# A change to a kernel

A Trainium2 kernel in raw Bass. Each change is traced through the code before it is run; then its result is given, and at the end why.

## The inputs

From the reference program:

~~~python
kernel_name = 'mk_perceiver_d2_seqx_r4_9baca3'
~~~

The reference program's inputs, by name, type and shape:

~~~text
x: float32 [1, 128, 256]
ctx_1024: float32 [1, 12544, 256]
mask_BxSxS2_bf1: bool [1, 128, 12544]
L0_xattn_Wq: float32 [256, 256]
L0_xattn_Wkv: float32 [256, 512]
L0_xattn_Wo: float32 [256, 256]
L0_attn_Wq: float32 [256, 768]
L0_attn_Wk: float32 [256, 768]
L0_attn_Wv: float32 [256, 1536]
L0_attn_Wg: float32 [256, 1536]
L0_attn_Wo: float32 [1536, 256]
L0_attn_conv_q: float32 [768, 4]
L0_attn_conv_k: float32 [768, 4]
L0_attn_conv_v: float32 [1536, 4]
L0_attn_Wgk: float32 [256, 12]
L0_attn_Wb: float32 [256, 12]
L0_attn_b_b: float32 [12]
L0_attn_A_log: float32 [12]
L0_attn_dt_bias: float32 [12]
L0_attn_g_norm_weight: float32 [128]
L0_ffn_router_w: float32 [8, 256]
L0_ffn_router_b: float32 [8]
L0_ffn_expert_w: float32 [8, 256, 256]
L0_ffn_expert_b: float32 [8, 256]
L1_xattn_Wq: float32 [256, 256]
L1_xattn_bq: float32 [256]
L1_xattn_Wk: float32 [256, 256]
L1_xattn_bk: float32 [256]
L1_xattn_Wv: float32 [256, 256]
L1_xattn_bv: float32 [256]
L1_attn_Wqkv: float32 [768, 256]
L1_attn_Wout: float32 [256, 256]
L1_attn_Wgate: float32 [256, 256]
L1_attn_bgate: float32 [256]
L1_attn_decay_param: float32 [16]
L1_ffn_Wg: float32 [256, 8]
L1_ffn_bg: float32 [8]
L1_ffn_We: float32 [8, 256, 256]
L1_ffn_be: float32 [8, 256]
~~~

## The kernel

This version passes the check below. Parts that the changes do not touch are left out, as marked.

~~~python
from contextlib import ExitStack
import concourse.bass as bass
from concourse import mybir
F32 = mybir.dt.float32
BF16 = mybir.dt.bfloat16
U8 = mybir.dt.uint8
ALU = mybir.AluOpType
ACT = mybir.ActivationFunctionType
AX = mybir.AxisListType
P = 128
D = 256
DC = D // P
M = 12544
# ... lines 14 to 19 left out
NCH = M // CH
# ... lines 21 to 25 left out
S0 = D0 ** -0.5
H1, D1 = 16, 16
S1 = D1 ** -0.5
# ... lines 29 to 34 left out
VW = H1 * (D1 + 1) + D1 - 1
NH, DK, DV = 12, 64, 128
# ... lines 37 to 45 left out
HL, DL = 16, 16
def build(nc, a, out):
# ... lines 48 to 50 left out
    def S(name):
        if name not in sems:
            sems[name] = nc.alloc_semaphore(name)
        return sems[name]
# ... lines 55 to 64 left out
    def nth(name):
        counts[name] = counts.get(name, 0) + 1
        return counts[name]
# ... lines 68 to 79 left out
    with ctx:
        psum = ctx.enter_context(nc.psum_tensor("bank", [P, 8, 512], F32))
        bank = [psum[:, i, :] for i in range(8)]
# ... lines 83 to 144 left out
        def load_later_weights(eng, part):
# ... lines 146 to 150 left out
            elif part == 1:
                get(Wc[:, :, 2 * KB * P:], wcols(a["L0_attn_Wv"]))
            elif part == 2:
                get(Wg[:], wcols(a["L0_attn_Wg"]))
            elif part == 3:
                get(Wo[:], wcols(a["L0_attn_Wo"], NH))
            elif part == 4:
                get(Wgb[:, :, 0:NH], wcols(a["L0_attn_Wgk"]))
                get(Wgb[:, :, NH:], wcols(a["L0_attn_Wb"]))
            elif part == 5:
# ... lines 161 to 163 left out
            elif part == 6:
# ... lines 165 to 210 left out
        PE0 = (
            "p0", "p1", "p2", "p3", "p4", "p5", "p6", "K0", "K1", "R", "K2", "K3", "S0", "S1", "J0", "S2", "S3", "V0", "J1", "S4", "S5",
            "V1", "S6", "S7", "V2", "J2", "V3", "V4", "J3", "V5", "V6")
        LAST0 = (
            "p0", "p1", "p2", "p3", "p4", "p5", "p6", "X0", "X1", "R", "X2", "P0", "P1", "P2", "X3", "X4", "P3", "X5", "X6", "P4", "P5", "P6")
        ACT0 = (
            "O", "K0", "K1", "K2", "K3", "J0", "V0", "J1", "V1", "V2", "J2", "V3", "E0", "V4", "E1", "J3", "E2", "V5", "E3", "V6", "F0")
        DVE0 = (
            ("T0", "T1", "T2", "T3", "Y") + tuple(f"A{i}" for i in range(6)) + ("Z", "S0", "S1", "A6", "A7", "S2", "S3", "A8", "A9", "A10",
             "S4", "S5", "A11", "S6", "S7", "M0", "A12", "A13", "A14", "A15"))
        SIDE0 = tuple(op for op in PE0 if op[0] in "KSJV")
        PRO0 = SIDE0[0:6] + ("S2", "S3", "W0", "J0") + SIDE0[9:]
        assert sorted(PRO0) == sorted(SIDE0 + ("W0",))
        KVO = tuple(op for op in SIDE0 if op[0] in "KJV")
# ... lines 225 to 239 left out
        def turn_context(dve, k, c, s, n):
# ... lines 241 to 243 left out
            if k == 0 and some(NKV * c):
                if turned_context(c) is ctxT0:
                    dve.wait_ge(S("kv0"), NKV * c)
                elif turned_context(c) is ctxL:
# ... lines 248 to 264 left out
        def first_gpsimd(pool):
# ... lines 266 to 269 left out
            pool.affine_select(out=ident[:], in_=ident[:], compare_op=ALU.not_equal, fill=1.0, base=0,
                                          pattern=[[-1, P]], channel_multiplier=1).then_inc(S("ident"), 1)
# ... lines 272 to 276 left out
            pool.memset(v[:, :, 0:H1 * (D1 + 1)].rearrange("p t (h d) -> p t h d", h=H1)[:, :, :, D1],
                        1.0).then_inc(S("v1_ones"), 1)
            pool.memset(v[:, :, H1 * (D1 + 1):], 0.0).then_inc(S("v1_ones"), 1)
        def first_vector(dve):
# ... lines 281 to 285 left out
            dve.tensor_scalar(q0[:].rearrange("p b q -> p (b q)"), bank[OB][:, 0:D], S0, None,
# ... lines 287 to 303 left out
        def kv_bank(op, s):
            return KV[(s + KVO.index(op)) % 2]
        def kv_done(op, c):
            return NKV * c + KVO.index(op) + 1
# ... lines 308 to 315 left out
        with nc.Block() as block:
            @block.gpsimd
            def _(pool):
# ... lines 319 to 325 left out
                pool.affine_select(out=tri[:], in_=tri[:], compare_op=ALU.is_ge, fill=0.0, base=0,
                                              pattern=[[1, P]], channel_multiplier=-1).then_inc(S("tri"), 1)
# ... lines 328 to 330 left out
                pool.affine_select(out=below[:], in_=below[:], compare_op=ALU.is_gt, fill=0.0, base=0,
                                              pattern=[[-1, P]], channel_multiplier=1).then_inc(S("below"), 1)
# ... lines 333 to 335 left out
                for n, z in enumerate(LEVELS[:-1]):
# ... lines 337 to 342 left out
                    pool.affine_select(out=v, in_=v, compare_op=ALU.is_ge, fill=0.0, base=first,
                                                  pattern=[[-2 * z, nb], [0, z]], channel_multiplier=1).then_inc(S("masks"), 1)
                    pool.wait_ge(S("masks"), nth("masks"))
                    pool.affine_select(out=v, in_=v, compare_op=ALU.is_ge, fill=0.0, base=z - 1 - first,
                                                  pattern=[[2 * z, nb], [0, z]], channel_multiplier=-1).then_inc(S("masks"), 1)
# ... lines 348 to 418 left out
            def _(pe):
                first_tensor(pe)
                def kv_free(op, c):
                    i = KVO.index(op)
                    if some(NKV * c + i - 1):
                        pe.wait_ge(S("kvread0"), NKV * c + i - 1)
                def side(op, c, s, n):
# ... lines 426 to 436 left out
                    elif op[0] == "W":
# ... lines 438 to 443 left out
                    elif op[0] == "J":
# ... lines 445 to 452 left out
                    elif op[0] == "S":
# ... lines 454 to 463 left out
                    elif op[0] == "V":
# ... lines 465 to 481 left out
                def copied(pe, t):
                    if t in BYDVE:
                        pe.wait_ge(S("pTv0"), BYDVE.index(t) + 1)
# ... lines 485 to 508 left out
                def step(c, s, n, plan=PE0):
                    for op in plan:
# ... lines 511 to 513 left out
                        elif op[0] == "P":
                            values(c, s, k)
                        elif op[0] in "pR":
                            if isinstance(c, int) and c == 0:
                                continue
                            if op[0] == "R":
# ... lines 520 to 527 left out
            def _(dve):
                first_vector(dve)
                def side(op, c, s, n):
# ... lines 531 to 533 left out
                    elif op[0] == "S":
# ... lines 535 to 548 left out
                    elif op[0] == "W":
# ... lines 550 to 557 left out
                    elif op[0] == "M":
# ... lines 559 to 602 left out
                def step(c, s, n):
                    first = isinstance(c, int) and c == 0
                    for op in DVE0:
                        if op[0] == "A":
                            turn_exps(c, s, op)
                        elif op == "Z":
                            if not first:
                                rescale(c - 1, 1 - s)
                        elif op == "Y":
# ... lines 612 to 623 left out
            def _(act):
                first_scalar(act)
                def side(op, c, s, n):
# ... lines 627 to 634 left out
                    elif op[0] == "W":
                        act.wait_ge(S("WT1_psum"), 1)
                        act.copy(WTq[:].rearrange("p k o -> p (k o)"), bank[OB]).then_inc(S("WT1"), 1)
                    elif op[0] == "J":
# ... lines 639 to 646 left out
                    elif op[0] == "V":
# ... lines 648 to 660 left out
                        act.copy(v1s[:, s, k, 0:H1 * (D1 + 1)].rearrange("p (h d) -> p h d", h=H1)[:, :, 0:D1],
                                 bank[kv_bank(op, s)][:, D:2 * D].rearrange("p (h d) -> p h d", h=H1)
                                 ).then_inc(S("kvread0"), 1)
                    elif op[0] == "E":
                        exps(c, s, 0, k)
                    elif op[0] == "F":
# ... lines 667 to 718 left out
        R = sb(gd, "R", [P, NH, P])
# ... lines 720 to 730 left out
        oh = R
# ... lines 732 to 748 left out
        with nc.Block() as block:
# ... lines 750 to 790 left out
            def _(dve):
# ... lines 792 to 828 left out
                dve.tensor_tensor(R[:], bc(tri[:], 1, [P, NH, P]), bc(gk[:], 2, [P, NH, P]), ALU.mult).then_inc(S("R"), 1)
# ... lines 830 to 917 left out
            def _(act):
# ... lines 919 to 952 left out
                def take_mid(t, n):
                    b, o = MIDBANK[t]
                    act.wait_ge(S("v1mid_psum"), t + n)
                    act.copy(v1s[:, 0, t:t + n, 0:H1 * (D1 + 1)].rearrange("p t (h d) -> p t h d", h=H1)[:, :, :, 0:D1],
                             bank[b][:, o:o + n * D].rearrange("p (t h d) -> p t h d", t=n, h=H1)).then_inc(S("v1mid"), n)
# ... lines 958 to 1026 left out
            def _(pe):
# ... lines 1028 to 1097 left out
                pe.wait_ge(S("R"), 1)
                for g in range(NG):
                    if g == 2:
                        pe.wait_ge(S("v1mid"), CT)
                    pe.matmul(bank[DB[g]][:], below[:], R[:, hb(g)].rearrange("p h t -> p (h t)"), start=True,
# ... lines 1103 to 1194 left out
        def experts(tag, router, router_rows, router_bias, expert_bias, top, last, loads=None, clears=None, turned=None):
# ... lines 1196 to 1303 left out
            def mixture_vector(dve):
# ... lines 1305 to 1314 left out
                for r in range(top):
# ... lines 1316 to 1321 left out
                    dve.tensor_scalar(eq[:], lg[:], best[:, 0:1], None, ALU.is_ge).then_inc(S(n("step")), 1)
# ... lines 1323 to 1327 left out
                    dve.tensor_scalar(pick[:], eq[:], best[:, 0:1], None, ALU.is_ge).then_inc(S(n("step")), 1)
# ... lines 1329 to 1336 left out
                dve.tensor_tensor(wt[:], ex[:], chosen[:], ALU.mult).then_inc(S(n("step")), 1)
                dve.wait_ge(S(n("step")), nth(n("step")))
                dve.tensor_reduce(total[:], ex[:] if top == 1 else wt[:], AX.X, ALU.add).then_inc(S(n("step")), 1)
                dve.wait_ge(S(n("step")), nth(n("step")))
                dve.reciprocal(total[:], total[:]).then_inc(S(n("step")), 1)
                dve.wait_ge(S(n("step")), nth(n("step")))
                dve.tensor_scalar(wt[:], wt[:], total[:, 0:1], None, ALU.mult).then_inc(S(n("wt")), 1)
                dve.wait_ge(S(n("wt")), nth(n("wt")))
                for e in range(E):
                    dve.wait_ge(S(n("y")), e // 2 + 1)
                    dve.scalar_tensor_tensor(out=xres[:], in0=bank[(5, 6, 7, 0)[e // 2]][:, (e % 2) * D:(e % 2 + 1) * D],
                                                 scalar=wt[:, e:e + 1], in1=xres[:], op0=ALU.mult, op1=ALU.add).then_inc(S(n("step")), 1)
                    dve.wait_ge(S(n("step")), nth(n("step")))
                dve.wait_ge(S(n("bias_psum")), 1)
                dve.tensor_tensor(xres[:], xres[:], bank[2][:, 0:D], ALU.add).then_inc(S(n("x")), 1)
                dve.wait_ge(S(n("x")), nth(n("x")))
            return mo, mixture_sync, mixture_gpsimd, mixture_tensor, mixture_scalar, mixture_vector
        lw = ExitStack()
        lraw = sb(lw, "lraw", [P, 10, D])
        lT = sb(lw, "lT", [P, DC, 10, P])
        dec = sb(lw, "dec", [P, DC])
        bg = sb(lw, "bg", [P, DC])
        blk16 = sb(lw, "blk16", [P, P])
        xb = ExitStack()
        acc1 = sb(xb, "acc1", [P, H1, D1 + 1])
        bv1 = sb(xb, "bv1", [P, D])
        rd1 = sb(xb, "rd1", [P, H1])
        o1 = sb(xb, "o1", [P, D])
        l1 = ExitStack()
        R1, PR = 3, 8
        qrows = sb(l1, "qrows", [KONES, 2, H1, P], BF16)
        krows = [sb(l1, f"krows{half}", [KONES, R1, H1, HW[half]], BF16) for half in range(2)]
        v1 = sb(l1, "v1", [P, R1, CT, VW])
        mx1 = sb(l1, "mx1", [P, 2, H1])
        run1 = sb(l1, "run1", [P, 2, H1])
        dm1 = sb(l1, "dm1", [P, 2, H1])
        f1 = sb(l1, "f1", [P, 2, H1])
        HP = 32
        neg1 = sb(l1, "neg1", [P, H1])
        n31 = sb(l1, "n31", [P, 3, HP], BF16)
        n3T1 = sb(l1, "n3T1", [3 * HP, 2, P], BF16)
        p1 = sb(l1, "p1", [P, PR, GH * P])
        ots1 = sb(l1, "ots1", [P, GH * P])
        HB = P // D1
        pickhome = v1[:, 2].rearrange("p t w -> p (t w)")[:, 0:3 * HB * KROWS // 2]
        picks = pickhome.bitcast(BF16).rearrange("p (l k r) -> p l k r", l=HB, k=3)
        q3 = sb(l1, "q3", [P, 3, DC, P], BF16)
        qf = sb(l1, "qf", [P, DC, P])
        def gather(sp, c, half):
            sp.dma_start(krows[half][0:KROWS, c % R1].rearrange("r h m -> r (h m)"),
                         kscr[half][c].rearrange("j (d h) b m -> (j d) (h b m)", d=D1)
                         ).then_inc(S(f"krows{half}_{c % R1}"), 16)
        def fetch_values(sp, c):
            sp.dma_start(v1[:, c % R1].rearrange("p t w -> p (t w)"),
                         vscr[c].rearrange("p t w -> p (t w)")).then_inc(S(f"v1_{c % R1}"), 16)
        def l1_loads(sp):
            o = (0, 6, 8, 10)
            for k, name in enumerate(("L1_attn_Wqkv", "L1_attn_Wout", "L1_attn_Wgate")):
                sp.dma_start(lraw[:, o[k]:o[k + 1]], wcols(a[name], o[k + 1] - o[k])).then_inc(S("lraw_in"), 16)
            dp = a["L1_attn_decay_param"].rearrange("(c h) -> c h", c=DC)
            for c in range(DC):
                sp.dma_start(dec[:, c:c + 1], dp[c].unsqueeze(1).to_broadcast([HL // DC, DL]).unsqueeze(2)
                             ).then_inc(S("dec_in"), 16)
            sp.dma_start(bg[:], a["L1_attn_bgate"].rearrange("(c p) -> p c", c=DC),
                         allow_slow_non_contiguous=True).then_inc(S("bg_in"), 16)
            sp.dma_start(bv1[:], a["L1_xattn_bv"].partition_broadcast(P)).then_inc(S("bv1_in"), 16)
            gather(sp, 0, 0)
            gather(sp, 0, 1)
            fetch_values(sp, 0)
        def l1_clears(pool):
            pool.memset(n31[:], 0.0).then_inc(S("n31_zero"), 1)
            pool.memset(acc1[:], 0.0).then_inc(S("acc1"), 1)
            pool.memset(run1[:], LOWEST).then_inc(S("run1_lowest"), 1)
            value_ones(pool, 1)
        def value_ones(pool, r):
            pool.memset(v1[:, r, :, 0:H1 * (D1 + 1)].rearrange("p t (h d) -> p t h d", h=H1)[:, :, :, D1],
                        1.0).then_inc(S("v1late_ones"), 1)
            pool.memset(v1[:, r, :, H1 * (D1 + 1):], 0.0).then_inc(S("v1late_ones"), 1)
        renew(("ew0_in",))
        v1late = v1[:, 1:3].rearrange("p r t w -> p (r t) w")
# ... lines 1417 to 1426 stand in the diff
        SM1, ST1, OT1 = (0, 2), (4, 5, 6), 7
# ... lines 1428 to 1442 stand in the diff
                    if c > 0:
                        yield "R", c - 1, 0
                elif op == "M":
                    if c + 1 < NCH:
                        yield "M", c + 1, 0
                else:
                    h = int(op[1:])
# ... lines 1450 to 1456 stand in the diff
            return SM1[SMPOS[op] % 2]
        def krow(h):
            return h % (P // D1) * DC + h // (P // D1)
        def second_sync(sp):
            def rows(c):
                sp.wait_ge(S("n3T1"), c + 1)
                for k in range(3):
                    sp.dma_start(qrows[KROWS + k:KROWS + k + 1, c % 2],
                                 n3T1[k * HP:k * HP + H1, c % 2, :]).then_inc(S(f"mrow1_{c % 2}"), 16)
            def late_weights(sp, part):
                if part == 0:
                    sp.dma_start(ew[:], a["L1_ffn_We"].rearrange("e (c p) d -> p (e c) d", p=P)).then_inc(S("moe1ew_in"), 16)
            gather(sp, 1, 0)
            gather(sp, 1, 1)
            sp.wait_ge(S("qpicked"), NPICK)
            sp.dma_start(qrows[0:KROWS, 1], qrows[0:KROWS, 0]).then_inc(S("qrows_copy"), 16)
            def store_late(r):
                sp.wait_ge(S("v1late"), r * CT)
                sp.dma_start(vscr[LATES[r - 1]].rearrange("p t w -> p (t w)"),
                             v1[:, r].rearrange("p t w -> p (t w)")).then_inc(S(f"vscr_late{r}"), 16)
            store_late(1)
            rows(0)
            gather(sp, 2, 0)
            gather(sp, 2, 1)
            store_late(2)
            for r in (1, 2):
                sp.wait_ge(S(f"vscr_late{r}"), 16)
                fetch_values(sp, r)
            for c in range(NCH):
                if R1 <= c + 2 < NCH:
                    sp.wait_ge(S("st1"), UNITS * c)
                    gather(sp, c + 2, 1)
                    sp.wait_ge(S("pv1"), UNITS * c)
                    fetch_values(sp, c + 2)
                if c + 1 < NCH:
                    rows(c + 1)
                if c + 3 < NCH:
                    sp.wait_ge(S("st1"), UNITS * c + HT[0] * 4)
                    gather(sp, c + 3, 0)
                else:
                    late_weights(sp, c + 3 - NCH)
        def make_picks(pool):
            pool.wait_ge(S("moe0wt"), 1)
            pool.memset(pickhome, 0.0).then_inc(S("picks"), 1)
            pool.wait_ge(S("picks"), 1)
            for j in range(NJ):
                pool.tensor_copy(picks[:, :, Q_TERM[j], j * D1:(j + 1) * D1],
                                 identb[:].rearrange("p (l d) -> p l d", d=D1)).then_inc(S("picks"), 1)
        def second_gpsimd(pool):
            def maximum(c):
                s = c % 2
                pool.wait_ge(S("run1"), c + 1)
                pool.tensor_scalar(neg1[:], run1[:, s], -1.0, None, ALU.mult).then_inc(S("maxstep1"), 1)
                if some(c):
                    pool.wait_ge(S("mt1"), c)
                pool.tensor_scalar(n31[:, 0, 0:H1], run1[:, s], -1.0, None, ALU.mult).then_inc(S("maxstep1"), 1)
                if some(c - 1):
                    pool.wait_ge(S("f1"), c - 1)
                pool.tensor_tensor(dm1[:, s], run1[:, 1 - s], run1[:, s], ALU.subtract).then_inc(S("dm1"), 1)
                pool.wait_ge(S("maxstep1"), 4 * c + 2)
                pool.tensor_tensor(neg1[:], neg1[:], n31[:, 0, 0:H1], ALU.subtract).then_inc(S("maxstep1"), 1)
                pool.wait_ge(S("maxstep1"), 4 * c + 3)
                pool.tensor_copy(n31[:, 1, 0:H1], neg1[:]).then_inc(S("maxstep1"), 1)
                pool.wait_ge(S("maxstep1"), 4 * c + 4)
                pool.tensor_tensor(n31[:, 2, 0:H1], neg1[:], n31[:, 1, 0:H1], ALU.subtract).then_inc(S("n31"), 1)
            def rescale(c):
# ... lines 1523 to 1528 stand in the diff
            value_ones(pool, 2)
            pool.wait_ge(S("v1late_ones"), 4)
            pool.wait_ge(S("q3"), 3)
            for half in range(2):
# ... lines 1533 to 1550 stand in the diff
                i = SMPOS[op] - 2
                if i >= 0:
                    kind, c, h = SMSEQ[i]
                    if kind == "S":
                        pe.wait_ge(S("smread1"), H1 * c + h + 1)
                    elif kind == "M":
                        pe.wait_ge(S("n3T1"), c + 1)
                    else:
                        pe.wait_ge(S("acc1"), 2 * c + 3)
            def score(c, h):
                r, b = c % R1, sm_bank(("S", c, h))
                if h == 0:
                    for half in range(2):
                        pe.wait_ge(S(f"krows{half}_{r}"), 16 * (c // R1 + 1))
                sm_free(("S", c, h))
                for half in range(2):
                    ins = pe.matmul(bank[b + half][:, 0:HW[half]], qrows[0:KROWS, 0, h, :],
                                    krows[half][0:KROWS, r, krow(h), :], start=True, stop=True)
                ins.then_inc(S("sm1"), 1)
            def turn_maximum(c):
                pe.wait_ge(S("n31"), c + 1)
                sm_free(("M", c, 0))
                pe.transpose(bankb[sm_bank(("M", c, 0))][0:3 * HP, 0:P], n31[:].rearrange("p k h -> p (k h)"),
                             identb[:]).then_inc(S("mt1"), 1)
            def turn(c):
                pe.wait_ge(S("ots1"), c + 1)
                sm_free(("R", c, 0))
                b = sm_bank(("R", c, 0))
                for j in range(4):
                    ins = pe.transpose(bank[b][:, j * P:(j + 1) * P], ots1[:, j * P:(j + 1) * P], ident[:])
                ins.then_inc(S("ob1"), 1)
            def side(kind, c, h):
                if kind == "S":
                    score(c, h)
                elif kind == "M":
                    turn_maximum(c)
                else:
                    turn(c)
            def scores(c, u):
                t, j, g = u // 4, u % 4, UNITS * c + u
                if u == 0:
                    if c == 0:
                        pe.wait_ge(S("krows_ones"), 2)
                    if c == 1:
                        pe.wait_ge(S("qrows_copy"), 16)
                    pe.wait_ge(S(f"mrow1_{c % 2}"), 48 * (c // 2 + 1))
                if some(g - 2):
                    pe.wait_ge(S("exp1"), g - 2)
                half = t // HT[0]
                cols = slice((t - half * HT[0]) * P, (t - half * HT[0] + 1) * P)
                for i in range(GH):
                    h = GH * j + i
                    ins = pe.matmul(bank[ST1[g % 3]][:, i * P:(i + 1) * P], krows[half][:, c % R1, krow(h), cols],
                                    qrows[:, c % 2, h, :], start=True, stop=True)
                ins.then_inc(S("st1"), 1)
            def values(c, u):
                t, j, g = u // 4, u % 4, UNITS * c + u
                pe.wait_ge(S("exp1"), g + 1)
                if u == 0:
                    if some(c):
                        pe.wait_ge(S("ots1"), c)
                    pe.wait_ge(S(f"v1_{c % R1}"), 16 * (c // R1 + 1))
                for i in range(GH):
                    h = GH * j + i
                    ins = pe.matmul(bank[OT1][32 * i:32 * i + 32, j * P:(j + 1) * P],
                                    v1[:, c % R1, t, h * (D1 + 1):h * (D1 + 1) + 32],
                                    p1[:, g % PR, i * P:(i + 1) * P],
                                    start=(u == 0), stop=(t == CT - 1), skip_group_check=True)
                ins.then_inc(S("pv1"), 1)
            spin(pe, 3, 10)
            ln_pe(pe, "ln2", 4)
            spin(pe, 3, 2)
            pe.wait_ge(S("ln2_hT"), 1)
            for b in range(DC):
                for i in range(DC):
                    ins = pe.matmul(bank[5][:, b * P:(b + 1) * P], WTq[:, i, b * P:(b + 1) * P],
                                    hT[:, i, :], start=(i == 0), stop=(i == DC - 1))
            ins.then_inc(S("q1_psum"), 1)
            pe.wait_ge(S("lraw_in"), 48)
            for i, b in enumerate(LB):
                for k in range(DC):
                    for c in range(2):
                        ins = pe.transpose(bank[b][:, (k * 2 + c) * P:(k * 2 + c + 1) * P],
                                           lraw[:, 2 * i + c, k * P:(k + 1) * P], ident[:])
                ins.then_inc(S("lT_psum"), 1)
            def late_values(i):
                b = LBANK[i % 3]
                if i >= 3:
                    pe.wait_ge(S("v1late"), i - 2)
                r, t = divmod(i, CT)
                for k in range(DC):
                    ins = pe.matmul(bank[b][:, 0:D], (ctxT0, ctxL)[r][:, k, t * P:(t + 1) * P],
# ... lines 1643 to 1649 stand in the diff
                                        q3[:, k].rearrange("p b q -> p (b q)"), start=(k == 0), stop=(k == 2))
# ... lines 1651 to 1666 stand in the diff
                scores(0, u)
            for c in range(NCH):
                for t in range(CT):
                    for k in range(SLOTS):
                        if k < 2:
                            for u in (4 * t + 2 * k + 4, 4 * t + 2 * k + 5):
                                if u < UNITS:
                                    scores(c, u)
                                elif c + 1 < NCH:
                                    scores(c + 1, u - UNITS)
                        else:
                            for u in range(4 * t, 4 * t + 4):
                                values(c, u)
                        for op in plan1(c, t, k):
                            side(*op)
            turn(NCH - 1)
        def second_vector(dve):
            def query():
                dve.wait_ge(S("q1_psum"), 1)
                for b in range(DC):
                    dve.tensor_scalar(qf[:, b], bank[5][:, b * P:(b + 1) * P], b1[:, 0, b:b + 1], S1,
                                                ALU.add, ALU.mult).then_inc(S("qf"), 1)
                    dve.wait_ge(S("qf"), nth("qf"))
                dve.tensor_copy(q3[:, 0], qf[:]).then_inc(S("q3"), 1)
                dve.wait_ge(S("q3"), nth("q3"))
                dve.tensor_tensor(qf[:], qf[:], q3[:, 0], ALU.subtract).then_inc(S("qf"), 1)
                dve.wait_ge(S("qf"), nth("qf"))
                dve.tensor_copy(q3[:, 1], qf[:]).then_inc(S("q3"), 1)
                dve.wait_ge(S("q3"), nth("q3"))
                dve.tensor_tensor(q3[:, 2], qf[:], q3[:, 1], ALU.subtract).then_inc(S("q3"), 1)
                dve.wait_ge(S("q3"), nth("q3"))
            def largest(c, h):
                b = sm_bank(("S", c, h))
                dve.wait_ge(S("sm1"), H1 * c + h + 1)
                dve.tensor_reduce(mx1[:, c % 2, h:h + 1],
                                  psum[:, b:b + 2, :].rearrange("p b n -> p (b n)")[:, 0:CH],
                                  AX.X, ALU.max).then_inc(S("smread1"), 1)
            def read_out(c):
                dve.wait_ge(S("pv1"), UNITS * (c + 1))
                if some(c):
                    dve.wait_ge(S("ob1"), c)
                dve.tensor_copy(ots1[:], bank[OT1][:]).then_inc(S("ots1"), 1)
            def running(c):
                s = c % 2
                dve.wait_ge(S("smread1"), H1 * (c + 1))
                if some(c):
                    dve.wait_ge(S("dm1"), c)
                dve.tensor_tensor(run1[:, s], run1[:, 1 - s], mx1[:, s], ALU.max).then_inc(S("run1"), 1)
            def add_values(c):
                dve.wait_ge(S("acc1"), 2 * c + 2)
                dve.wait_ge(S("ob1"), c + 1)
                dve.tensor_tensor(acc1[:], acc1[:],
                                  bank[sm_bank(("R", c, 0))].rearrange("p (h d) -> p h d", h=H1)[:, :, 0:D1 + 1],
                                  ALU.add).then_inc(S("acc1"), 1)
            def side(kind, c, h):
                if kind == "S":
                    largest(c, h)
                    if h == H1 - 1:
                        running(c)
                elif kind == "R":
                    add_values(c)
            ln_dve(dve, "ln2")
            dve.wait_ge(S("bv1_in"), 16)
            dve.tensor_tensor(xres[:], xres[:], bv1[:], ALU.add).then_inc(S("x3"), 1)
            query()
            dve.wait_ge(S("bg_in"), 16)
            for op in PRO1:
                side(*op)
            for c in range(NCH):
                if some(c):
                    read_out(c - 1)
                for t in range(CT):
                    for k in range(SLOTS):
                        for op in plan1(c, t, k):
                            side(*op)
            read_out(NCH - 1)
            add_values(NCH - 1)
        def second_scalar(act):
            def rows_of_maximum(c):
                act.wait_ge(S("mt1"), c + 1)
                act.copy(n3T1[:, c % 2, :], bankb[sm_bank(("M", c, 0))][0:3 * HP, 0:P]).then_inc(S("n3T1"), 1)
# ... lines 1748 to 1756 left out
            for i, b in enumerate(LB):
                act.wait_ge(S("lT_psum"), i + 1)
                act.copy(lT[:, :, 2 * i:2 * i + 2, :], bank[b][:].rearrange("p (k c o) -> p k c o", k=DC, c=2)
                         ).then_inc(S("lT"), 1)
            for i in range(NPICK):
                act.wait_ge(S("qpick_psum"), i + 1)
                act.copy(qrows[0:KROWS, 0].rearrange("r (b l) q -> r l b q", b=DC)[:, 2 * i:2 * i + 2],
                         bank[PBANK[i]][0:KROWS].rearrange("r (l b q) -> r l b q", l=2, b=DC)).then_inc(S("qpicked"), 1)
            def take_late(i):
# ... lines 1766 to 1768 left out
                act.copy(v1late[:, i, 0:H1 * (D1 + 1)].rearrange("p (h d) -> p h d", h=H1)[:, :, 0:D1],
                         bank[LBANK[i % 3]][:, 0:D].rearrange("p (h d) -> p h d", h=H1)).then_inc(S("v1late"), 1)
            for i in range(LATE_FIRST):
# ... lines 1772 to 1775 left out
            for i in range(LATE_FIRST, LU):
# ... lines 1777 to 1779 left out
            for c in range(NCH):
                for t in range(CT):
                    for k in range(SLOTS):
                        if k < 2:
                            for u in (4 * t + 2 * k + 4, 4 * t + 2 * k + 5):
                                if u < UNITS:
                                    softmax(c, u)
                                elif c + 1 < NCH:
                                    softmax(c + 1, u - UNITS)
                        for kind, d, h in plan1(c, t, k):
                            if kind == "M":
# ... lines 1791 to 1807 left out
        def linear_vector(dve):
# ... lines 1809 to 1811 left out
            o3 = o1[:].rearrange("p (h d) -> p h d", h=H1)
            dve.tensor_tensor(o3, acc1[:, :, 0:D1], bc(rd1[:], 2, [P, H1, D1]), ALU.mult).then_inc(S("lstep"), 1)
# ... lines 1814 to 1879 left out
        def linear_tensor(pe):
# ... lines 1881 to 1892 left out
            for b in range(6):
                o = bank[3][:, b * P:(b + 1) * P] if b < 4 else bank[4][:, (b - 4) * P:(b - 3) * P]
                for k in range(DC):
                    ins = pe.matmul(o, lT[:, k, b, :], hT[:, k, :], start=(k == 0), stop=(k == DC - 1))
# ... lines 1897 to 1903 left out
            pe.matmul(bank[5][:, 0:D], blk16[:], qs[:].rearrange("p c t -> p (c t)"), start=True,
# ... lines 1905 to 1909 left out
            for b in range(DC):
                for k in range(DC):
                    ins = pe.matmul(bank[6][:, b * P:(b + 1) * P], lT[:, k, 8 + b, :], ol[:, k, :],
# ... lines 1913 to 1917 left out
            for k in range(DC):
                ins = pe.matmul(bank[5][:, 0:D], kvp[:, k, :], lT[:, k, 6:8, :].rearrange("p c o -> p (c o)"),
# ... lines 1920 to 1976 left out
~~~

## The check

Each version is built for the chip and then run in the instruction-level simulator with its race detector on. The run must end, and the outputs must be finite and agree with the reference within bounds. A version can fail by a data race, a semaphore race, a deadlock, NaN or inf, wrong values, a read of memory that it has not written, or a refusal by the build. The simulator fills memory that was never written with NaN and refuses most reads of bytes that still belong to an earlier tile. The race detector takes semaphore waits and drains, with what follows from them, as order. Queue order serves between TensorE's matmuls and transposes, except in the row-tile case below; on another engine it does not order a compute instruction's write after an earlier compute instruction's read, whatever the distance. It also counts as data races, when nothing orders them, two engines on one PSUM bank and 32-partition quadrant, reads included; two matmuls from different row tiles of one tiling mode into one bank and quadrant; and two Pool instructions in which different Q7 cores both read or both write the same 16 partitions, the cores being counted from each operand's start partition. A wait on an engine's compute instruction covers its earlier compute instructions. Most reads of SBUF or PSUM bytes last written under another tensor's name are refused, padding included.

## Change 1, to the kernel above

~~~diff
--- before.py
+++ after.py
@@ -1417,10 +1417,10 @@
         LATES = (LATE, NCH - 1)
         LU = 2 * CT
         LBANK = (4, 5, 7)
-        LAFTER = (0, 1, 3, 4, 6, 7, 9, 10, 12, 13, 15, 18, 20)
-        LATE_FIRST = 1 + sum(1 for n in LAFTER if n <= H1 + 1)
+        LAFTER = (4, 5, 6, 7, 8, 9, 10, 11, 12, 13, 14, 15)
+        LATE_FIRST = 2 + sum(1 for n in LAFTER if n <= H1 + 1)
         NPICK = 4
-        PBANK = (3, 6, 7, 0)
+        PBANK = (4, 5, 6, 7)
         moe0 = experts("moe0", a["L0_ffn_router_w"], True, a["L0_ffn_router_b"], a["L0_ffn_expert_b"], 1, False,
                 l1_loads, l1_clears,
                 p1[:].rearrange("p r n -> p (r n)").rearrange("p (k e d) -> p k e d", k=DC, e=E))
@@ -1428,15 +1428,15 @@
         LB = (6, 7, 0, 1, 2)
         UNITS = CT * H1 // GH
         SLOTS = 3
-        SPLIT = 8
+        SPLIT = 6
         PLAN1 = (
-            (("S8",), ("S9",), ("R",)),
-            (("S10",), ("S11",), ("S12",)),
-            (("S13",), ("S14",), ("S15",)),
-            (("S0",), ("S1",), ()),
-            (("M",), ("S2",), ("S3",)),
-            (("S4",), ("S5",), ()),
-            (("S6",), ("S7",), ()))
+            (("S6",), ("S7",), ("R",)),
+            (("S8",), ("S9",), ("S10",)),
+            (("S11",), ("S12",), ("S13",)),
+            (("S14",), ("S15",), ("S0",)),
+            (("S1",), ("M",), ("S2",)),
+            (("S3",), ("S4",), ()),
+            (("S5",), (), ()))
         def plan1(c, t, k):
             for op in PLAN1[t][k]:
                 if op == "R":
@@ -1450,7 +1450,7 @@
                     d = c + 1 + (h < SPLIT)
                     if d < NCH:
                         yield "S", d, h
-        PRO1 = tuple(("S", 0, h) for h in range(H1)) + (("S", 1, 0), ("M", 0, 0)) + tuple(("S", 1, h) for h in range(1, SPLIT))
+        PRO1 = tuple(("S", 0, h) for h in range(H1)) + (("S", 1, 0), ("S", 1, 1), ("S", 1, 2), ("M", 0, 0)) + tuple(("S", 1, h) for h in range(3, SPLIT))
         SMSEQ = PRO1 + tuple(op for c in range(NCH) for t in range(CT) for k in range(SLOTS) for op in plan1(c, t, k)) + (("R", NCH - 1, 0),)
         SMPOS = {op: i for i, op in enumerate(SMSEQ)}
         def sm_bank(op):
@@ -1523,6 +1523,15 @@
                 pool.wait_ge(S("acc1"), 2 * c + 1)
                 pool.wait_ge(S("f1"), c + 1)
                 pool.tensor_tensor(acc1[:], acc1[:], bc(f1[:, c % 2, :], 2, [P, H1, D1 + 1]), ALU.mult).then_inc(S("acc1"), 1)
+            def block_mask():
+                pool.memset(blk16[:], 1.0).then_inc(S("blk16"), 1)
+                pool.wait_ge(S("blk16"), nth("blk16"))
+                v = blk16[:].rearrange("p (b u) -> p b u", u=DL)
+                pool.affine_select(out=v, in_=v, compare_op=ALU.is_ge, fill=0.0, base=0,
+                                              pattern=[[-DL, P // DL], [0, DL]], channel_multiplier=1).then_inc(S("blk16"), 1)
+                pool.wait_ge(S("blk16"), nth("blk16"))
+                pool.affine_select(out=v, in_=v, compare_op=ALU.is_ge, fill=0.0, base=DL - 1,
+                                              pattern=[[DL, P // DL], [0, DL]], channel_multiplier=-1).then_inc(S("blk16"), 1)
             make_picks(pool)
             ln_pool(pool, "ln2")
             pool.wait_ge(S("qpick_psum"), NPICK)
@@ -1533,18 +1542,12 @@
                 pool.memset(krows[half][KROWS:KONES].rearrange("p s h m -> p (s h m)").bitcast(F32),
                             TWO_ONES).then_inc(S("krows_ones"), 1)
                 pool.wait_ge(S("krows_ones"), half + 1)
-            pool.memset(blk16[:], 1.0).then_inc(S("blk16"), 1)
-            pool.wait_ge(S("blk16"), nth("blk16"))
-            v = blk16[:].rearrange("p (b u) -> p b u", u=DL)
-            pool.affine_select(out=v, in_=v, compare_op=ALU.is_ge, fill=0.0, base=0,
-                                          pattern=[[-DL, P // DL], [0, DL]], channel_multiplier=1).then_inc(S("blk16"), 1)
-            pool.wait_ge(S("blk16"), nth("blk16"))
-            pool.affine_select(out=v, in_=v, compare_op=ALU.is_ge, fill=0.0, base=DL - 1,
-                                          pattern=[[DL, P // DL], [0, DL]], channel_multiplier=-1).then_inc(S("blk16"), 1)
             for c in range(NCH):
                 maximum(c)
                 if c:
                     rescale(c - 1)
+                else:
+                    block_mask()
             rescale(NCH - 1)
         def second_tensor(pe):
             def sm_free(op):
@@ -1643,7 +1646,7 @@
                                     Wv01[:, k, 1, :], start=(k == 0), stop=(k == DC - 1))
                 ins.then_inc(S("v1late_psum"), 1)
             def pick_rows(i):
-                pe.wait_ge(S("lT"), (0, 1, 2, 3)[i])
+                pe.wait_ge(S("lT"), (0, 0, 1, 2)[i])
                 for l in range(2):
                     for k in range(3):
                         ins = pe.matmul(bank[PBANK[i]][0:KROWS, l * D:(l + 1) * D], picks[:, 2 * i + l, k, :],
@@ -1651,16 +1654,21 @@
                 ins.then_inc(S("qpick_psum"), 1)
             pe.wait_ge(S("picks"), NJ + 1)
             pe.wait_ge(S("q3"), 3)
-            for i in range(NPICK):
-                pick_rows(i)
-            late_values(0)
+            pick_rows(0)
+            pick_rows(1)
             pe.wait_ge(S("lT"), len(LB))
-            pe.wait_ge(S("qpicked"), NPICK)
             for n, op in enumerate(PRO1):
+                if n < 8:
+                    pe.wait_ge(S("qpicked"), n // 2 + 1)
                 side(*op)
-                if n in LAFTER:
-                    late_values(LAFTER.index(n) + 1)
-                elif n > len(PRO1) - 7:
+                if n < 2:
+                    pick_rows(n + 2)
+                if n == 3:
+                    late_values(0)
+                    late_values(1)
+                elif n in LAFTER:
+                    late_values(LAFTER.index(n) + 2)
+                elif n > len(PRO1) - 5:
                     spin(pe, 6, 2)
             pe.wait_ge(S("v1late"), LU)
             for u in range(4):
~~~

### Trace

**Step 1, the hunks in order.**
- Hunk 1: `LAFTER` becomes 4..15 (12 entries), `LATE_FIRST` becomes 2 + count, and `PBANK` becomes (4, 5, 6, 7).
- Hunk 2: `SPLIT` becomes 6 and `PLAN1` is reshuffled. This touches the score ring on banks 0-3, `mx1`, `krows` and the maximum M.
- Hunk 3: `PRO1` places M after S(1,2).
- Hunks 4 and 5: the `blk16` build on Pool moves from before the chunk loop to after `maximum(0)`.
- Hunk 6: `pick_rows` waits on `lT` with (0, 0, 1, 2).
- Hunk 7: picks 2 and 3 move into the `PRO1` loop. The single `qpicked >= 4` wait becomes `n // 2 + 1` for n < 8. `late_values(0)` and `late_values(1)` run at n = 3, and the spin threshold changes.

**Step 2, counts.** `PLAN1` has 7 rows indexed by t, so CT = 7, `LU` = 14 and UNITS = 28 (GH = 4). Late units issued are 0 and 1 at n = 3, then `LAFTER.index(n) + 2` = 2..13 for n = 4..15, which makes 14. `LATE_FIRST` = 2 + 12 = 14, so ScalarE's second late loop is empty. `len(PRO1)` = 16 + 3 + 1 + 3 = 23, and M sits at n = 19, after the last late unit at n = 15. All 14 copies on ScalarE can precede `rows_of_maximum(0)`. These counts agree.

**Step 3, are the new pick banks free when picks begin?** Pick 0 goes to bank 4 and pick 1 to bank 5. Bank 5 held the query product, which VectorE reads in `query()` before the third `q3` increment. `pe.wait_ge(S("q3"), 3)` stands before the picks, and the in-between waits on `qf` and `q3` cover both reads. Bank 4 belonged to `ln_pe(pe, "ln2", 4)`, and `ln2_hT` is waited on. The body of `ln_pe` is left out. Picks 2 and 3 use banks 6 and 7, the first two of `LB` = (6, 7, 0, 1, 2). Their `lT` waits of 1 and 2 match, and `pe.wait_ge(S("lT"), len(LB))` already precedes the loop.

**Step 4, do scores read only picked heads?** ScalarE's copy i fills l = 2i, 2i+1 for both b, where head = 8b + l. Heads 0,1 need `qpicked` 1, heads 2,3 need 2, heads 4,5 need 3 and heads 6,7 need 4. `n // 2 + 1` gives exactly 1,1,2,2,3,3,4,4. Heads 8..15 come after the wait for 4 at n = 6. The operand reads are ordered.

**Step 5, does the same wait also protect the PSUM banks reused by late values?** The old `qpicked >= NPICK` wait preceded every `PRO1` op, though `late_values(0)` came before it, on bank 4, which no old pick used. With the new order:
- n = 0: wait 1, S(0,0), `pick_rows(2)` into bank 6.
- n = 1: wait 1, S(0,1), `pick_rows(3)` into bank 7.
- n = 2: wait 2, S(0,2).
- n = 3: wait 2, S(0,3), `late_values(0)` into bank 4 and `late_values(1)` into bank 5. ScalarE's copies of picks 0 and 1 (banks 4, 5) are complete at `qpicked` 2, so both are safe.
- n = 4: wait 4 // 2 + 1 = 3, S(0,4), `late_values(2)`. `LBANK[2 % 3]` = 7.

Bank 7 is also `PBANK[3]`. Its reader is ScalarE's copy i = 3, `bank[PBANK[i]][0:KROWS]`, which raises `qpicked` from 3 to 4. The wait of 3 covers only copies 0, 1 and 2, so bank 6 is released but bank 7 is not.

**Step 6, can another wait close bank 7?** In `late_values`, the `v1late` wait stands under `if i >= 3`, so i = 2 has none; the matmuls follow directly. S(0,4) goes through `sm_free`: position 4 - 2 = 2 gives `smread1 >= 3`, an increment from VectorE's `largest(0, 2)`. `largest` waits only for `sm1`, which PE raises. The earlier VectorE work in `second_vector` waits on nothing after ScalarE's pick copy 3. The `krows` waits occur only at h = 0 and are DMA counts. `lT >= 5` refers to ScalarE instructions before the pick copies. PE order puts `pick_rows(3)` before `late_values(2)`, but says nothing about ScalarE's read between them. `qpicked >= 4` is first demanded at n = 6. `late_values(3)` at n = 5 waits for `v1late >= 1`, which ScalarE raises after all four copies, but it is issued after unit 2.

The two accesses overlap: the late matmul writes columns 0:D of bank 7, while the copy reads rows 0:KROWS over the whole bank. The Trainium skill's PSUM page states that two engines on one bank and quadrant are not arbitrated and must be semaphore-guarded. Here this is an unordered write after read, which can also lose pick 3's data.

**Step 7, hang check for the prologue.** ScalarE's copies 2 and 3 need `qpick_psum` 3 and 4, raised at n = 0 and n = 1. Those points need only `qpicked` 1. `late_values(3)` needs `v1late` 1, reachable after copy 3. Pool's `qpick_psum >= 4` is reachable too, and protects `picks` from `value_ones(pool, 2)`. M at position 19 waits through position 17, S(1,1), for `smread1 >= 18`; position 21 waits for `n3T1 >= 1`, which ScalarE reaches after its late copies. No cycle shows.

**Step 8, steady plan.** Within chunk c, h = 6..15 serve c + 1 up to (t, k) = (3, 1), so `running(c + 1)` precedes M at (4, 1). S0..S5 then serve c + 2. `rows(c + 1)` needs M, and `scores(c + 1, 0)` first comes at t = 6, k = 0. S(c+2, 0) rewrites `mx1[c % 2]` after `running(c + 1)`, whose `dm1 >= c + 1` wait follows Pool's wait for `run1 >= c + 1`, so the old read is ordered. R at (0, 2) follows `read_out(c - 1)`. `gather(c + 2, 1)` needs `st1 >= 28c`, already issued before the new scores. The last trips are filtered by `d < NCH`.

**Step 9, `blk16`.** Its three Pool operations keep their internal waits and only run after `maximum(0)`. `rescale(0)` comes later at c = 1. The consumer's wait in `linear_tensor` is left out; nothing printed reads `blk16` in between.

**Step 10, weighing.** The pick and late-value bank overlap on bank 7 is unordered on every build: the wait is 3 where the reader's completion is 4. Nothing examined before it stops the run. A data race between ScalarE's read of pick 3 and PE's `late_values(2)` is the expected first failure; wrong values would be a consequence only if timing lets the write land early.

Verdict before the run: it fails with a data race (chance of passing: 4 in 100).

### Result

The version failed with a data race.

~~~text
PsumBankConflict: PSUM bank conflict (core 0): PE WRITE(bank) and the earlier Activation READ(bank) both use PSUM bank 7, partitions 0-31, and nothing orders them: the earlier instruction is Activation instruction #592 and engine PE is only synchronized with Activation instructions through #591.
Prior Instruction I-10159 : ACT TensorCopy wait:S[qpick_psum]>=4 out=[dt.bfloat16@qrows_set+768:[[4096, 96], [128, 2], [1024, 2], [1, 128]]] in=[dt.float32@bank_set+3584:[[4096, 96], [1, 512]]]  update:S[qpicked]++1
Current Instruction I-5173 :  PE Matmult out=[dt.float32@bank_set+3584:[[4096, 128], [1, 256]]] in=[dt.float32@Wv01_set+256:[[1024, 128], [1, 256]], dt.float32@ctxT0_set+256:[[1792, 128], [1, 128]]] start_tensor_calc=True stop_tensor_calc=False tile_size=(128, 128) tile_position=(0, 0) 
~~~

## Trying a fix

Steps 5 and 6 found this. PE's write to bank 7 is `late_values(2)`, `LBANK[2]` = 7, at n = 4; Activation #592 waits `qpick_psum` >= 4 and reads bank 7 as copy 3. PE is synchronized through #591, copy 2, by `qpicked` >= 3. The repair tried here supplies `qpicked` >= 4 before unit 2.

~~~diff
--- before.py
+++ after.py
@@ -1668,4 +1668,6 @@
                     late_values(1)
                 elif n in LAFTER:
+                    if n == LAFTER[0]:
+                        pe.wait_ge(S("qpicked"), NPICK)
                     late_values(LAFTER.index(n) + 2)
                 elif n > len(PRO1) - 5:
~~~

With `qpicked` >= 4 before `late_values(2)`, copy 3 has finished reading bank 7. The fourth increment needs only `pick_rows(3)`, issued at n = 1, so no cycle arises, and the later waits of 3 and 4 are already met. Banks 4 and 5 were released by the wait of 2, and reuse from unit 3 is covered by `v1late`. The remaining risk is a second fault in the reshuffled plan or in left-out ScalarE code; the printed counts show none. Chance of passing: 88 in 100.

The patched version passed the check.

The run confirms that a wait for all four pick copies before `late_values(2)` removes the bank 7 conflict, and that no later fault stops the check; the patched version was not run on a chip. The patch cures the fault and keeps every hunk of the change. It gives up the overlap of unit 2 with the fourth copy, which was the race itself. S(0,5) at n = 5, whose own wait is 3, now also follows that copy. No other printed place needs mending. No hunk was tested alone.

## Why change 1 failed

The rule comes from the message and from the Trainium skill's PSUM page: two engines on one bank and quadrant need a semaphore between them. Before the change, pick 3 sat in bank 0 and pick 2 in bank 7, and the full `qpicked` wait stood ahead of unit 2.

On a chip an overlap in time raises `PSUM_COLLISION` and spoils the read, and a matmul that lands earlier overwrites pick 3. Whether the timing meets it is not run.

The trace in hindsight. The forecast before the first run was right. Steps 5 and 6 decided it, and they hold. Step 2's claim that ScalarE's 14 copies precede `rows_of_maximum(0)` and step 7's "after its late copies" rest partly on left-out ScalarE lines; step 3 leaves the body of `ln_pe` open. The first result shows that bank 7 was the first fault met. It does not by itself settle the steady plan or `blk16`; the patched version, which keeps both and the change's `LAFTER` and `LATE_FIRST` as well, does so for the simulator only.

To carry over. When a change moves PSUM producers to other banks and splits one full wait into staged counts, list the next access by another engine to each bank and quadrant, and check that the count reached there, or some other wait, covers the last access before it, not only the operands the next instruction needs.
